# A change to a kernel

A Trainium2 kernel in Tile for eight cores. Each change is traced through the code before it is run; then its result is given, and at the end why.

## The inputs

From the reference program:

~~~python
kernel_name = 'mk_macaron_d2_jaxref_r8_83d8ac'
~~~

The reference program's inputs, by name, type and shape, before any split over the cores:

~~~text
L0_attn_x: bfloat16 [16, 512, 128]
L0_attn_Wq: bfloat16 [128, 128]
L0_attn_bq: bfloat16 [128]
L0_attn_Wk: bfloat16 [128, 128]
L0_attn_bk: bfloat16 [128]
L0_attn_Wv: bfloat16 [128, 128]
L0_attn_bv: bfloat16 [128]
L0_attn_Wo: bfloat16 [128, 128]
L0_attn_bo: bfloat16 [128]
L0_ffn_router_w: bfloat16 [128, 8]
L0_ffn_w1: bfloat16 [8, 128, 256]
L0_ffn_w3: bfloat16 [8, 128, 256]
L0_ffn_w2: bfloat16 [8, 256, 128]
L1_attn_ln_w: bfloat16 [128]
L1_attn_ln_b: bfloat16 [128]
L1_attn_W_qkv: bfloat16 [128, 384]
L1_attn_b_qkv: bfloat16 [384]
L1_attn_W_proj: bfloat16 [128, 128]
L1_attn_b_proj: bfloat16 [128]
L1_ffn_Wg: bfloat16 [128, 8]
L1_ffn_bg: bfloat16 [8]
L1_ffn_W1: bfloat16 [8, 128, 512]
L1_ffn_b1: bfloat16 [8, 512]
L1_ffn_W2: bfloat16 [8, 512, 128]
L1_ffn_b2: bfloat16 [8, 128]
~~~

## The kernel

This version passes the check below. Parts that the changes do not touch are left out, as marked.

~~~python
import concourse.bass as bass
import concourse.tile as tile
from concourse import mybir
BF = mybir.dt.bfloat16
HF = mybir.dt.float16
F32 = mybir.dt.float32
AF = mybir.ActivationFunctionType
OP = mybir.AluOpType
AX = mybir.AxisListType
P = 128
NB = 2
NT = 4
T = 512
E = 8
EPS = 1e-5
SCALE = 1.0 / (8.0 ** 0.5)
SHIFT1 = 30.0
SAFE = (1e18, 1e33)
LAGS = (0.5, 0.0, 0.3, 0.3)
URGENT = 40.0
def input_shard_spec():
    return {"L0_attn_x": (("core_a", "core_b", "hbm"), None, None)}
LAT = {"PE": 0.20, "ACT": 0.13, "DVE": 0.13, "POOL": 0.13, "SP": 2.0}
PSUM_BASE = {"mm": 0, "y": 4, "misc": 6}
class Buf:
    def __init__(self, tag=None, ap=None, shape=None, dt=None):
        self.tag, self.ap, self.shape, self.dt = tag, ap, shape, dt
        self.writers, self.readers, self.users = [], [], 0
        self.slot = None
    def __getitem__(self, k):
        return self.ap[k]
class Op:
    __slots__ = ("eng", "dur", "fn", "deps", "succ", "bufs", "prio", "left", "bias", "ready", "end", "idx", "lag", "tile")
class Graph:
    def __init__(self):
        self.ops = []
        self.bias = 0.0
    def op(self, eng, dur, fn, r=(), w=(), rw=(), after=(), lag=0.0, tile=None):
        o = Op()
        o.tile = tile
        o.lag = lag
        o.eng, o.dur, o.fn, o.bias, o.idx = eng, dur, fn, self.bias, len(self.ops)
        o.succ, o.ready, o.end = [], 0.0, None
        deps = set(after)
        for b in r:
            deps.update(b.writers)
            b.readers.append(o)
        for b in rw:
            deps.update(b.writers)
            deps.update(b.readers)
            b.writers, b.readers = [o], []
        for b in w:
            b.writers.append(o)
        o.bufs = list(dict.fromkeys(list(r) + list(w) + list(rw)))
        for b in o.bufs:
            b.users += 1
        o.deps = deps
        for d in deps:
            d.succ.append(o)
        o.left = len(deps)
        self.ops.append(o)
        return o
    def schedule(self, slots, alloc):
        for o in reversed(self.ops):
            o.prio = o.dur + max((s.prio - s.bias + (LAT.get(o.eng, 0.0) if s.eng != o.eng else 0.0) for s in o.succ), default=0.0)
            o.prio += o.bias
        free = {}
        state = {t: [0.0] * n for t, n in slots.items()}
        cand = [o for o in self.ops if o.left == 0]
        order, tiling = [], None
        def pick(b, taken=()):
            st = [None if (b.tag, i) in taken else t for i, t in enumerate(state[b.tag])]
            if b.shape == "pair":
                fit = [(max(st[i], st[i + 1]), i) for i in (0, 2) if st[i] is not None and st[i + 1] is not None]
            else:
                fit = [(t, i) for i, t in enumerate(st) if t is not None]
            return min(fit) if fit else None
        while cand:
            best = {}
            for o in cand:
                t = max(free.get(o.eng, 0.0), o.ready)
                ok, taken = True, set()
                for b in o.bufs:
                    if b.tag is not None and b.slot is None:
                        p = pick(b, taken)
                        if p is None:
                            ok = False
                            break
                        taken.add((b.tag, p[1]))
                        t = max(t, p[0])
                if not ok:
                    continue
                k = best.get(o.eng)
                if k is None or (t + 0.03 < k[0]) or (t <= k[0] + 0.03 and o.prio > k[1].prio):
                    best[o.eng] = (t, o)
            assert best, [(o.eng, o.prio, [b.tag for b in o.bufs]) for o in cand]
            t, o = min(best.values(), key=lambda x: (x[0], -x[1].prio))
            cand.remove(o)
            for b in o.bufs:
                if b.tag is not None and b.slot is None:
                    b.slot = pick(b)[1]
                    state[b.tag][b.slot] = None
                    if b.shape == "pair":
                        state[b.tag][b.slot + 1] = None
            o.end = t + o.dur
            if o.eng == "PE" and o.tile != tiling:
                o.end += 0.12
                tiling = o.tile
            free[o.eng] = o.end
            order.append((t, len(order), o))
            for b in o.bufs:
                b.users -= 1
                if b.users == 0 and b.tag is not None:
                    e = o.end + LAT.get(o.eng, 0.0)
                    state[b.tag][b.slot] = e
                    if b.shape == "pair":
                        state[b.tag][b.slot + 1] = e
            for s in o.succ:
                s.left -= 1
                s.ready = max(s.ready, o.end + s.lag + (LAT.get(o.eng, 0.0) if s.eng != o.eng or o.eng == "DVE" else 0.0))
                if s.left == 0:
                    cand.append(s)
        assert len(order) == len(self.ops), "operations left over"
        for t, _, o in sorted(order, key=lambda x: x[:2]):
            for b in o.bufs:
                if b.ap is None:
                    alloc(b)
            if o.fn is not None:
                o.fn()
        return max(o.end for o in self.ops)
def kernel(tc, ins, outs):
    nc = tc.nc
    V, S, G, PE, SY = nc.vector, nc.scalar, nc.gpsimd, nc.tensor, nc.sync
    ET = mybir.EngineType
    from contextlib import ExitStack
    ctx = ExitStack()
    with ctx:
        cp = ctx.enter_context(tc.sbuf_pool(name="consts", bufs=1))
        ps = ctx.enter_context(tc.psum_pool(name="ps", bufs=1))
        gr = Graph()
        slots = {"mm": 4, "y": 2, "misc": 2}
        sb = {}
        def tag(name, n, shape, dt):
            sb[name] = [cp.tile(shape, dt, name="%s_%d" % (name, i)) for i in range(n)]
            slots[name] = n
        for name, n, shape, dt in (
            ("st", 3, [P, NT, 6], F32), ("mv", 4, [P, NT, 2], F32), ("ve", 3, [P, NT], F32), ("rstd", 4, [P, NT], F32),
            ("nb", 3, [P, NT], F32), ("xn", 2, [P, NT, P], HF), ("xT", 4, [P, T], HF),
            ("l", 3, [P, NT, E], F32), ("m8", 3, [P, NT, E], F32), ("d", 3, [P, NT, E], F32), ("th", 3, [P, NT, E], F32),
            ("msk", 3, [P, NT, E], F32), ("den", 3, [P, NT, E], F32), ("ex", 3, [P, NT, E], F32),
            ("em", 3, [P, NT, E], F32), ("s2", 3, [P, NT], F32), ("s8", 3, [P, NT], F32), ("r2", 3, [P, NT], F32), ("wd", 3, [P, NT], F32),
            ("comb", 4, [P, NT, E], F32), ("cb", 3, [P, NT, E], HF), ("cT", 3, [P, T], HF),
            ("cbc", 8, [P, T], HF), ("xw", 10, [P, T], HF), ("sg", 10, [P, T], HF), ("h", 5, [P, T], HF),
            ("h1", 5, [P, 2, T], HF), ("QT", 2, [P, 8, T], HF), ("KT", 2, [P, T], HF), ("qa", 2, [P, T], HF),
            ("p0", 5, [P, 4, 2, 160], BF), ("p1", 5, [P, 4, T], BF), ("r", 2, [P, T], F32), ("o", 2, [P, T], F32),
            ("oT", 2, [P, T], HF), ("z", 3, [P, P], F32), ("zc", 2, [P, T], F32), ("junk", 1, [P, T], F32), ("tot", 2, [P, 2], F32), ("Vz", 2, [P, NT * 4, 160], HF),
        ):
            tag(name, n, shape, dt)
        uid = [0]
        def alloc(b):
            if b.tag in PSUM_BASE:
                shape = [P, 2, T] if b.shape == "pair" else b.shape
                key = "%s%d_%s_%s" % (b.tag, b.slot, "x".join(map(str, shape)), "h" if b.dt == HF else "b" if b.dt == BF else "f")
                b.ap = ps.tile(shape, b.dt or F32, name=key, tag=key, offset=2048 * (PSUM_BASE[b.tag] + b.slot))
            elif b.tag is not None:
                b.ap = sb[b.tag][b.slot]
        def sbuf(t):
            return Buf(t)
        def psum(t, shape, dt=F32):
            return Buf(t, shape=shape, dt=dt)
        def const(name, shape, dt):
            return Buf(None, cp.tile(shape, dt, name=name))
        def op(eng, dur, fn, **kw):
            return gr.op(eng, dur, fn, **kw)
        xb = [const("xb%d" % b, [P, NT, P], BF) for b in range(NB)]
        rw = const("rw", [P, E], BF)
        w1 = [const("w1%d" % i, [P, n, 256], BF) for i, n in enumerate((2, 6))]
        w3 = [const("w3%d" % i, [P, n, 256], BF) for i, n in enumerate((2, 6))]
        w2 = [const("w2%d" % i, [P, n, 2, P], BF) for i, n in enumerate((2, 6))]
        wraw = const("wraw", [P, 4, P], BF)
        bcols = const("bcols", [P, 6], BF)
        wqkv1 = const("wqkv1", [P, 3 * P], BF)
        wproj1 = const("wproj1", [P, P], BF)
        bob = const("bob", [P, 2, P], BF)
        b2 = const("b2", [P, P], BF)
        wgx = const("wgx", [P, E], BF)
        wgb = const("wgb", [P, E], BF)
        big = cp.tile([P, E * (1024 + 16)], BF, name="big")
        W1x = Buf(None, big[:, 0:E * 512].rearrange("p (e f) -> p e f", e=E))
        W1b = Buf(None, big[:, E * 512:E * 1024].rearrange("p (e f) -> p e f", e=E))
        W2 = const("W2", [P, E, 4, P], BF)
        def arrives(t, *bufs):
            op("DMA%d" % uid[0], t, None, w=bufs)
            uid[0] += 1
        def ldx(b):
            SY.dma_start(out=xb[b][:], in_=ins["L0_attn_x"][b].rearrange("(p t) h -> p t h", t=NT))
        ldx(0)
        SY.dma_start(out=rw[:], in_=ins["L0_ffn_router_w"][:, :])
        for i, (a, z) in enumerate(((0, 2), (2, 8))):
            SY.dma_start(out=w1[i][:], in_=ins["L0_ffn_w1"][a:z].rearrange("e h f -> h e f"))
            SY.dma_start(out=w3[i][:], in_=ins["L0_ffn_w3"][a:z].rearrange("e h f -> h e f"))
            SY.dma_start(out=w2[i][:], in_=ins["L0_ffn_w2"][a:z].rearrange("e (f c) h -> f e c h", f=P))
            if i == 0:
                ldx(1)
        for i, n in enumerate(("Wq", "Wk", "Wv", "Wo")):
            SY.dma_start(out=wraw[:, i, :], in_=ins["L0_attn_" + n][:, :])
        colsrc = [ins["L0_attn_bq"], ins["L0_attn_bv"],
                  ins["L1_attn_b_qkv"][0:128], ins["L1_attn_b_qkv"][256:384],
                  ins["L1_attn_ln_w"], ins["L1_attn_ln_b"]]
        with nc.allow_non_contiguous_dma(reason="bias columns"):
            for i, s_ in enumerate(colsrc):
                SY.dma_start(out=bcols[:, i:i + 1], in_=s_.rearrange("(p o) -> p o", o=1))
        SY.dma_start(out=bob[:, 0, :], in_=ins["L0_attn_bo"][:].partition_broadcast(P))
        SY.dma_start(out=bob[:, 1, :], in_=ins["L1_attn_b_proj"][:].partition_broadcast(P))
        SY.dma_start(out=wqkv1[:], in_=ins["L1_attn_W_qkv"][:, :])
        SY.dma_start(out=wproj1[:], in_=ins["L1_attn_W_proj"][:, :])
        arrives(2.4, xb[0])
# ... lines 218 to 225 left out
        mhalf = cp.tile([P, 8], F32, name="mhalf")
        G.memset(mhalf[:], -0.5)
        ident = cp.tile([P, P], BF, name="ident")
# ... lines 229 to 231 left out
        identh = cp.tile([P, P], HF, name="identh")
# ... lines 233 to 244 left out
        warm = cp.tile([P, T], BF, name="warm")
        V.memset(warm[:], 0.0)
        wps = ps.tile([P, T], F32, name="wps", tag="wps", offset=2048 * (PSUM_BASE["misc"] + 1))
# ... lines 248 to 255 left out
        def fill(dur, fn, *bufs):
            op("POOL", dur, fn, w=bufs, after=rst)
        for t_ in sb["Vz"]:
            S.activation(t_[:].rearrange("p a b -> p (a b)"), warm[:, 0:1].to_broadcast([P, NT * 4 * 160]), AF.Copy)
        def make_sel():
            G.affine_select(out=sel[:], in_=sel[:], compare_op=OP.not_equal, fill=1.0, base=0,
                            pattern=[[-1, E], [0, P]], channel_multiplier=1)
        def make_ones():
            G.memset(onesz[:], 0.0)
            G.memset(onesz[:].rearrange("p (s w) -> p s w", w=40)[:, :, 0:8], 1.0)
        def make_mask():
            G.memset(mask[:], 1.0)
            G.affine_select(out=mask[:], in_=mask[:], compare_op=OP.is_ge, fill=0.0, base=0,
                            pattern=[[1, 160]], channel_multiplier=-1)
            G.affine_select(out=mask[:], in_=mask[:], compare_op=OP.is_ge, fill=0.0, base=31,
                            pattern=[[-1, 160]], channel_multiplier=1)
# ... lines 272 to 275 left out
        pay = [cp.tile([P, w], BF, name="pay%d" % i) for i, w in enumerate(width)]
# ... lines 277 to 279 left out
        okr = cp.tile([P, 1], HF, name="okr")
        okf = cp.tile([P, 1], F32, name="okf")
        flag = cp.tile([1, 1], mybir.dt.int32, name="flag")
        R = {n: sb[n][0] for n in ("st", "mv", "ve", "xn", "xT", "l", "m8", "d", "msk", "ex", "em", "s2", "s8", "cb", "comb",
# ... lines 284 to 287 left out
        def redo(b):
            x = xs[b]
            nA, nB = [0], [0]
            def bank(i, shape, dt=F32):
                key = "redo%d_%s_%s" % (i, "x".join(map(str, shape)), "h" if dt == HF else "f")
                return ps.tile(shape, dt, name=key, tag=key, offset=2048 * (PSUM_BASE["misc"] + i))
# ... lines 294 to 462 left out
        def mm1(out, lhsT, rhs, start=True, stop=True, **kw):
            PE.matmul(out, lhsT, rhs, start=start, stop=stop, **kw)
        rst = []
        def urgent(f):
            def g(*a, **k):
                gr.bias, old = URGENT, gr.bias
                r = f(*a, **k)
                gr.bias = old
                return r
            return g
# ... lines 473 to 475 left out
            def f():
                for t in range(NT):
                    V.bn_stats(st[:, t, :], x[:, t, :])
            op("DVE", 0.81, f, r=[x], w=[st])
            def f():
                for t in range(NT):
                    V.bn_aggr(mv[:, t, :], st[:, t, :])
                V.tensor_scalar(ve[:], mv[:, :, 1], EPS, None, OP.add)
# ... lines 484 to 504 left out
            def f():
                for t in range(NT):
                    PE.transpose(tp[:, t, :], xn[:, t, :], identh[:])
            op("PE", 0.30, f, r=[xn], w=[tp])
            def f():
                o, i = (xT[:].rearrange("h (p t) -> h t p", t=NT), tp[:]) if natural else \
                    (xT[:], tp[:].rearrange("p t q -> p (t q)"))
                if act:
                    S.activation(o, i, AF.Copy)
                else:
                    V.tensor_copy(o, i)
            op("ACT" if act else "DVE", 0.48 if act else 0.6 if natural else 0.33, f, r=[tp], w=[xT])
            return xT
        def transposed(cb, cT):
            ctp = psum("misc", [E, NT, P], HF)
            def f():
                for t in range(NT):
                    PE.transpose(ctp[:, t, :], cb[:, t, :], identh[:])
            op("PE", 0.30, f, r=[cb], w=[ctp])
            op("DVE", 0.33, lambda: V.tensor_copy(cT[0:E, :], ctp[:].rearrange("p t q -> p (t q)")), r=[ctp], w=[cT])
# ... lines 525 to 528 left out
            def f():
                for t in range(NT):
                    mm1(lp[:, t, :], xT[:, t * P:(t + 1) * P], wr[:])
            op("PE", 0.1, f, r=[xT, wr], w=[lp])
            def f():
                for t in range(NT):
                    V.max(m8[:, t, :], lp[:, t, :])
                V.tensor_tensor(dm[:], m8[:, :, 1], m8[:, :, 0], OP.subtract)
# ... lines 537 to 539 left out
            def f():
                V.tensor_tensor(k1[:], lp[:], m8[:, :, 0:1].to_broadcast([P, NT, E]), OP.is_ge)
                V.tensor_tensor(k2[:], lp[:], m8[:, :, 1:2].to_broadcast([P, NT, E]), OP.is_ge)
            op("DVE", 0.2, f, r=[lp, m8], w=[k1, k2])
            def f():
                if exp:
                    V.tensor_scalar(wl[:], th[:], 1.0, None, OP.add)
                    V.reciprocal(wd[:], wl[:])
                    V.tensor_scalar(wl[:], wd[:], -0.5, 0.5, OP.mult, OP.add)
                    V.tensor_scalar(wd[:], wd[:], -0.5, None, OP.add)
                else:
                    V.tensor_scalar(wl[:], th[:], 0.25, 0.25, OP.mult, OP.add)
                    V.tensor_scalar(wd[:], th[:], -0.5, None, OP.mult)
            op("DVE", 0.6 if exp else 0.15, f, r=[th], w=[wl, wd])
            def f():
                V.tensor_tensor(k2[:], k2[:], wl[:].unsqueeze(2).to_broadcast([P, NT, E]), OP.mult)
                V.tensor_tensor(k1[:], k1[:], wd[:].unsqueeze(2).to_broadcast([P, NT, E]), OP.mult)
                V.tensor_tensor(cb[:], k1[:], k2[:], OP.add)
# ... lines 558 to 565 left out
            def f():
                for t in range(NT):
                    mm1(lp[:, t, :], xT[:, t * P:(t + 1) * P], wr[:])
            op("PE", 0.1, f, r=[xT, wr], w=[lp])
            def f():
                V.tensor_copy(l[:], lp[:])
                for t in range(NT):
                    V.max(m8[:, t, :], l[:, t, :])
            op("DVE", 0.55, f, r=[lp], w=[l, m8])
            def f():
                V.tensor_tensor(d[:], l[:], m8[:, :, 0:1].to_broadcast([P, NT, E]), OP.subtract)
                V.tensor_tensor(msk[:], l[:], m8[:, :, 1:2].to_broadcast([P, NT, E]), OP.is_ge)
            op("DVE", 0.2, f, r=[l, m8], w=[d, msk])
            op("ACT", 0.12, lambda: S.activation(th[:], d[:], AF.Tanh, scale=0.5), r=[d], w=[th])
            def f():
                V.tensor_scalar(den[:], th[:], -1.0, 1.0, OP.mult, OP.add)
                V.reciprocal(den[:], den[:])
            op("DVE", 0.5, f, r=[th], w=[den])
            def f():
                V.scalar_tensor_tensor(ex[:], th[:], 1.0, den[:], OP.add, OP.mult)
                V.tensor_tensor(em[:], ex[:], msk[:], OP.mult)
                V.tensor_reduce(s2[:], em[:], AX.X, OP.add)
                if eps:
                    V.tensor_reduce(s8[:], ex[:], AX.X, OP.add)
                    V.scalar_tensor_tensor(s2[:], s8[:], eps, s2[:], OP.mult, OP.add)
            op("DVE", 1.0 if eps else 0.6, f, r=[msk, th, den], w=[em, s2, ex] + ([s8] if eps else []))
            def f():
                V.reciprocal(r2[:], s2[:])
                V.scalar_tensor_tensor(comb[:], em[:], 0.5, r2[:].unsqueeze(2).to_broadcast([P, NT, E]),
                                       OP.mult, OP.mult)
                V.tensor_copy(cb[:], comb[:])
# ... lines 597 to 619 left out
        def wsel(w, e):
            return (w[0], e) if e < 2 else (w[1], e - 2)
        drams = []
        def ffn0_head(x, act, exp):
            mv, rs = stats(x)
            xT = normT(x, mv, rs, act=act)
            cT, early = route2(xT, rw, exp)
            return xT, cT, early
        def ffn0(x, xout, act, tab):
            xT, cT, _ = ffn0_head(x, act, False)
            if not act:
                wb = psum("y", [P, T])
                for i in range(16):
                    op("PE", 0.22, lambda: mm1(wb[:], warm[:, 0:P], warm[:]), w=[wb], after=xT.writers)
            return ffn0_body(x, xout, tab, xT, cT, E, 2 if act else 9)
        def ffn0_body(x, xout, tab, xT, cT, near=2, ahead=2):
            cD = None
            if near < E:
                cD = Buf(None, nc.dram_tensor("gates%d" % len(drams), [E, T], HF))
# ... lines 639 to 657 left out
                    def down(a2=a2, e_=e_, fc=fc, h=h):
                        for t in range(NT):
                            mm1(y[:, t, :], h[:, t * P:(t + 1) * P], a2[:, e_, fc, :],
                                start=n[0] == 0, stop=n[0] >= 4 * (2 * E - 1), skip_group_check=True)
                            n[0] += 1
# ... lines 663 to 671 left out
            def f():
                for t in range(NT):
                    mm1(yb[:, t, :], cT[:, t * P:(t + 1) * P], b2[:])
# ... lines 675 to 686 left out
                    def f(e=e, fh=fh, g=g, nc_=nc_, cols=cols, one=one):
                        gv = g[:].rearrange("p (k n) -> p k n", k=4) if one else \
                            g[:].rearrange("p b (k n) -> p (b k) n", k=nc_ // 2)
                        for c in range(nc_):
                            mm1(gv[:, c, :], W1[e][:].rearrange("h (f c) -> h c f", c=4)[:, fh * nc_ + c, :],
                                xT[:, cols])
# ... lines 693 to 695 left out
                    def down(e=e, fh=fh, h=h, y=y, n=n, nc_=nc_, units=units, tiles=tiles, one=one):
                        hv = h[:, 0, :].rearrange("p (k n) -> p k n", k=4) if one else \
                            h[:].rearrange("p b (k n) -> p (b k) n", k=nc_ // 2)
                        for t in range(tiles):
                            for c in range(nc_):
                                mm1(y[:, t, :], hv[:, c, t * P:(t + 1) * P], W2[:, e, fh * nc_ + c, :],
                                    start=n[0] == 0, stop=fh == units - 1 and c == nc_ - 1, skip_group_check=True)
                                n[0] += 1
# ... lines 704 to 708 left out
                def f(e=e, y=y, p0=p0, dst=dst, tiles=tiles):
                    for t in range(tiles):
                        V.scalar_tensor_tensor(dst[:, t, :] if dst is not x else x[:, p0 + t, :], y[:, t, :],
                                               comb[:, p0 + t, e:e + 1], x[:, p0 + t, :], OP.mult, OP.add)
# ... lines 713 to 721 left out
            def copy(o, i):
                if act:
                    S.activation(o, i, AF.Copy)
                else:
                    V.tensor_copy(o, i)
# ... lines 727 to 732 left out
            def f():
                for t in range(NT):
                    mm1(vp[:, t, :], zT[:, t * P:(t + 1) * P], wv[:])
# ... lines 736 to 739 left out
        def av(acc, lhs, s, kt, rhs, cols, first, last):
            for j in range(4):
                mm1(acc[32 * j:32 * j + 32, cols], lhs(kt * 4 + j, s), rhs(j), start=first, stop=last,
                    skip_group_check=True)
        def ones_l(kj, s):
            return onesz[:, 32 * s:32 * s + 32]
# ... lines 746 to 773 left out
        def project(oT, wo, x, natural):
            y = psum("misc", [P, NT, P])
            def f():
                for t in range(NT):
                    l = oT[:].rearrange("c (p t) -> c t p", t=NT)[:, t, :] if natural else oT[:, t * P:(t + 1) * P]
                    mm1(y[:, t, :], l, wo[:])
            op("PE", 0.27, f, r=[oT, wo], w=[y])
            op("DVE", 0.6, lambda: V.tensor_tensor(x[:], y[:], x[:], OP.add), r=[y], rw=[x])
        def attn0(x, act, tab, prev, b):
# ... lines 783 to 787 left out
            O, Z = psum("y", [P, T]), psum("y", [P, T])
# ... lines 789 to 797 left out
                        def f(s=s, kp=kp, jj=jj, g=g, ws=ws):
                            for kk in range(2):
                                kt = kp * 2 + kk
                                for c in range(2):
                                    r = slice(64 * c + 32 * jj, 64 * c + 32 * jj + 32)
                                    mm1(g[:, c, kk * 160:kk * 160 + ws[kk]], KT[r, kt * P:(kt + 1) * P],
                                        QT[r, s, kt * P:kt * P + ws[kk]])
# ... lines 805 to 809 left out
                        def f(eng, kp=kp, jj=jj, Pb=Pb, ws=ws, s=s):
                            if kp == 0:
                                d = Pb[:, jj::2]
                                eng.tensor_tensor(d, d, mask[:].unsqueeze(1).unsqueeze(1).to_broadcast([P, 2, 2, 160]),
                                                OP.mult)
                            else:
                                for kk in range(2):
                                    d = Pb[:, jj::2, kk, 0:ws[kk]]
                                    eng.tensor_tensor(d, d, mask[:, 0:ws[kk]].unsqueeze(1).to_broadcast([P, 2, ws[kk]]),
                                                    OP.mult)
# ... lines 820 to 825 left out
                    def f(s=s, kp=kp, Pb=Pb, ws=ws):
                        a = n[0] == 0
                        n[0] += 1
                        for acc, lhs in ((O, lambda kj, s: Vz[:, kj, 32 * s:32 * s + 32]), (Z, ones_l)):
                            for kk in range(2):
                                kt = kp * 2 + kk
                                av(acc, lhs, s, kt, lambda j: Pb[:, j, kk, 0:ws[kk]],
                                   slice(kt * P, kt * P + ws[kk]), a and kk == 0, n[0] == 8 and kk == 1)
# ... lines 834 to 837 left out
        def attn1(x, tab, prev, b):
            mv, rs = stats(x)
            vz, rs2, r12 = sbuf("ve"), sbuf("rstd"), sbuf("rstd")
            def f():
                V.tensor_tensor(vz[:], rs[:], rs[:], OP.mult)
                V.tensor_tensor(vz[:], vz[:], mv[:, :, 1], OP.mult)
                V.tensor_scalar(vz[:], vz[:], EPS, None, OP.add)
# ... lines 845 to 853 left out
                def f(t=t, z=z):
                    G.tensor_tensor(z[:], z[:], bout[:, 1, :], OP.add)
                    G.tensor_tensor(x[:, t, :], x[:, t, :], z[:], OP.add)
                op("POOL", 0.8, f, r=[bout, z], rw=[x])
            O, Z = psum("y", [P, T]), psum("y", [P, T])
            acts, ss, avs, n = [], [], [], [0]
            for s in range(4):
                for kt in range(NT):
                    Pb = sbuf("p1")
                    for jj in range(2):
                        g = psum("mm", "pair")
                        def f(s=s, kt=kt, jj=jj, g=g):
                            for c in range(2):
                                r = slice(64 * c, 64 * c + 64)
                                mm1(g[:, c, :], KT[r, kt * P:(kt + 1) * P], QT[r, 4 * jj + s, :])
                        ss.append(op("PE", 0.27, f, r=[KT, QT], w=[g], after=ss[-1:] + tab[1], tile=64))
                        acts.append(op("ACT", 0.9, lambda jj=jj, g=g, Pb=Pb: S.activation(
                            Pb[:, jj::2, :], g[:], AF.Exp, bias=-SHIFT1, scale=SCALE), r=[g], w=[Pb], after=tab[0]))
                    def f(s=s, kt=kt, Pb=Pb):
                        a = n[0] == 0
                        n[0] += 1
                        for acc, lhs in ((O, lambda kj, s: Vz[:, kj, 32 * s:32 * s + 32]), (Z, ones_l)):
                            av(acc, lhs, s, kt, lambda j: Pb[:, j, :], slice(0, T), a, n[0] == 16)
# ... lines 877 to 880 left out
            def f():
                V.tensor_reduce(ms[:, 0:8], ident[:].rearrange("p (j s d) -> p s j d", s=8, d=8), AX.XY, OP.add)
                V.tensor_tensor(ms[:, 8:12], ms[:, 0:4], ms[:, 4:8], OP.add)
            op("DVE", 0.4, f, w=[ms])
            tpw = psum("misc", [P, 4, P], BF)
            def f():
                for i in range(4):
                    PE.transpose(tpw[:, i, :], wraw[:, i, :], ident[:])
# ... lines 889 to 893 left out
            def f():
                for i in range(2):
                    mm1(lb[:, i:i + 1], wqkv1[:, 2 * i * P:(2 * i + 1) * P], bcols[:, 5:6])
            op("PE", 0.1, f, r=[wqkv1, bcols], w=[lb])
            def f():
                V.tensor_tensor(bt[:, 2:4], lb[:], bc32[:, 2:4], OP.add)
                V.tensor_copy(bt[:, 0:2], bc32[:, 0:2])
                V.tensor_copy(btb[:], bt[:])
# ... lines 902 to 906 left out
            def f():
                mm1(po[:, 0, :], btb[:, 1:2].to_broadcast([P, P]), wo0[:])
                mm1(po[:, 1, :], btb[:, 3:4].to_broadcast([P, P]), wproj1[:])
            op("PE", 0.15, f, r=[btb, wo0, wproj1], w=[po])
            op("DVE", 0.34, lambda: V.tensor_tensor(bout[:], po[:], bob[:], OP.add), r=[po, bob], w=[bout])
        def prep_late(after):
            op("POOL", 0.1, lambda: G.tensor_tensor(wgh[:], wgx[:], wgb[:], OP.subtract), r=[wgx, wgb], w=[wgh])
            for e in range(E):
                op("POOL", 1.11, lambda e=e: G.tensor_tensor(W1[e][:], W1x[:, e], W1b[:, e], OP.subtract),
                   r=[W1x, W1b], w=[W1[e]], after=after)
# ... lines 917 to 922 left out
        def send(i, queue):
            b, a, n = pieces[i]
            with tc.collective(replica_groups=[list(range(8))], shared_outs=[every[i]], sems=1) as cc:
                (recv,) = cc.sems
                cc.remote_dma_broadcast_einops(every[i], pay[i][:], remote_sem=recv, repeat="R p f -> S p R f")
                cc.wait_inc(recv, 16, acquire=[every[i]])
            for r in range(0, 8, 2):
                queue.dma_start(out=out[:].rearrange("(r b) (p t) h -> b p r t h", b=NB, t=NT)[b, :, r:r + 2, a:a + n],
                                in_=every[i][:, r:r + 2, 0:n * P].rearrange("p r (t h) -> p r t h", t=n))
        def table(acts, fn=None):
            over = op("NONE", 0.0, None, after=acts)
            return [op("ACT", 1.28, fn, after=[over])], [over]
# ... lines 935 to 975 left out
        with tc.manual_schedule(engines={ET.PE, ET.Activation, ET.DVE, ET.Pool, ET.SP}):
# ... lines 977 to 979 left out
            cnt = ps.tile([1, 1], F32, name="cnt", tag="cnt", offset=2048 * PSUM_BASE["misc"])
# ... lines 981 to 989 left out
~~~

## The check

Each version is built for the chip and then run in the instruction-level simulator with its race detector on. The run must end, and the outputs must be finite and agree with the reference within bounds. A version can fail by a data race, a semaphore race, a deadlock, NaN or inf, wrong values, a read of memory that it has not written, or a refusal by the build. The simulator fills memory that was never written with NaN and refuses most reads of bytes that still belong to an earlier tile. Tile gives a tile its slot at its first write; tiles of one tag take their slots in the order in which the code first writes them, while other ready work may be reordered; a deadlock over slots is found when the kernel is built.

## Change 1, to the kernel above

~~~diff
--- before.py
+++ after.py
@@ -14,7 +14,7 @@
 E = 8
 EPS = 1e-5
 SCALE = 1.0 / (8.0 ** 0.5)
-SHIFT1 = 30.0
+SHIFT1 = -120.0
 SAFE = (1e18, 1e33)
 LAGS = (0.5, 0.0, 0.3, 0.3)
 URGENT = 40.0
~~~

### Trace

1. The diff has one hunk. `SHIFT1 = 30.0` becomes `SHIFT1 = -120.0`. The printed use is in `attn1`: `S.activation(Pb[:, jj::2, :], g[:], AF.Exp, bias=-SHIFT1, scale=SCALE)`, which reads a PSUM pair of tag `mm` and writes a slot of tag `p1`, `[P, 4, T]` BF. No shape, tag, bank, semaphore or index is touched.

2. Legality of the operand. The bias was the immediate -30.0 and is now the immediate 120.0. The Trainium skill on ScalarE gives `func(scale * in + bias)` with scale and bias as immediates or `[128,1]` pointers. A finite positive immediate is of the same kind. The build has no new space or operand to judge.

3. Order and slots. Does the value alter the list scheduler? `Graph.schedule` uses `dur`, `prio`, `lag` and the slot states. The activation's duration remains the literal 0.9. So `mm` pairs still start at slot 0 or 2, `p1` still has five slots, and O and Z still take the two `y` banks. The dependencies `r=[g], w=[Pb]` do not depend on the number. No race or slot deadlock arises in this part.

4. The number, first trip: s=0, kt=0, jj=0. The PE writes `g[:, c, :]` for c=0,1 from 64 rows of `KT` and `QT`. ACT then computes exp(g * 0.35355 + 120). For a score g=0 this is exp(120), about 1.3e52. The largest fp32 is about 3.4e38, reached near exp(88.7), and bf16 has the same exponent range. The result is +inf unless g * 0.35355 < -31.3, that is g < about -88.

5. Could every score lie below -88? Scores are inner products of normalised activations through `wqkv1`, over all 512 keys and queries. They include pairs of both signs in any ordinary draw, and the `bias=-30` of the passing code guards against large positive ones. At a middle trip (s=2, kt=1) and the last (s=3, kt=3, jj=1) the same expression is evaluated. With 16 blocks, each with 4 x 512 columns on 128 partitions, an all-below -88 draw is not credible. Overflow occurs from the first block.

6. What the inf meets next. `av(acc, lhs, s, kt, lambda j: Pb[:, j, :], slice(0, T), a, n[0] == 16)` multiplies Pb with `Vz` and with `ones_l`. `make_ones` clears `onesz` and sets ones only in `[:, :, 0:8]` of each 40-wide group. The slice 32s to 32s+32 has ones at its columns 8s to 8s+8 and zeros elsewhere. A zero times inf is NaN. Each output row of `Z` accumulates across the four s, so even rows that had ones at one s receive NaN from the others. `O` gets NaN likewise from the zero columns of `Vz`.

7. Does a fallback replace those values? The file has `SAFE = (1e18, 1e33)`, the tag `tot`, `okr`, `okf`, an int32 `flag` and `redo(b)` with its own `bank` helper. This looks like a range test on the denominators followed by a recomputation. A comparison with NaN normally gives false and could select `redo`. The comparison and the body of `redo` are left out, as is the rest of `attn1`, so whether the final output is repaired cannot be decided from printed lines.

8. Does the fallback remove the inf on the way? No. The test needs the denominators, so it runs after the activations of `attn1` have written `Pb` and after the matmuls have written `Z`. The check names finite outputs, and its NaN or inf failure may be met at the instruction that makes the value. The inf stands in the ACT output before any `flag` exists.

9. Other half, `attn0`: it uses `p0` and the mask multiply. Its exponential is in an omitted line, and no printed line ties it to `SHIFT1`; that is left open. Race and semaphore structure in `send` is the same for any data: one `recv` wait of 16 per piece. If `redo` runs, its PSUM tiles `redo0_...` and `redo1_...` sit on the misc banks through ordinary tiles; the lines that would show a hazard are left out.

10. Weighing. The certain event is overflow of the exponential in the first `attn1` block, followed by NaN in `O` and `Z` through the zero columns. The only route to a pass is the `SAFE` and `redo` path taking over, with transient non-finite values tolerated. The forecast is a non-finite value met on the way, ahead of any wrong value.

Verdict before the run: it produces NaN or inf (chance of passing: 36 in 100).

### Result

The version produced NaN or inf.

~~~text
concourse.bass_interp.WorkerFailure: Worker process crashed during simulation: 1 (exit code 1), 2 (exit code 1), 3 (exit code 1), 4 (exit code 1), 5 (exit code 1), 6 (exit code 1), 7 (exit code 1), 8 (exit code 1)
Worker 1 raised bass_rust.NonfiniteError: dt.float32@mm0_128x2x512_f_2548_set:[[1024, 128], [1, 1024]]_acted has 131045 nonfinite elements, 99.97940063476563%
(The other workers' errors are in this exception's `raised`, and on stderr.)
~~~

## Why change 1 failed

Another version passed the same check. Against the failing version:

~~~diff
--- before.py
+++ after.py
@@ -14,7 +14,7 @@
 E = 8
 EPS = 1e-5
 SCALE = 1.0 / (8.0 ** 0.5)
-SHIFT1 = -120.0
+SHIFT1 = 92.0
 SAFE = (1e18, 1e33)
 LAGS = (0.5, 0.0, 0.3, 0.3)
 URGENT = 40.0
~~~

The message names `mm0_128x2x512_f`, the fp32 PSUM pair on slot 0 of tag `mm`, and `_acted`, so the checker stopped on the value an activation computed from it. The printed activation on such a pair in `attn1` is `AF.Exp, bias=-SHIFT1, scale=SCALE`. The bias became +120, so the result is exp(0.35355·g + 120). fp32 overflows past exp(88.7), hence for every g above about -88.5. Of 128 × 1024 = 131072 elements, 131045 overflowed and 27 did not, which fits. The rule, non-finite values refused at the activation that computes them, comes from the message; the overflow is arithmetic on the code.

`SHIFT1 = 92.0` makes the bias -92, so overflow needs a scaled score above about 180.7. That removes the inf. Whether the fast result is then used, or `SAFE = (1e18, 1e33)` rejects the denominators and `redo` recomputes, is in left-out lines, so the pass does not show that 92 is a usable shift.

On the chip, an inf stored in `Pb` would make NaN in `O` and `Z`. The likely guard is the range test with `okf`, `flag` and `redo`, whose lines are left out; the fallback after an overflow was not run. On a chip this overflow may be an intermediate that the fallback discards; the run shows only that the checker objects.

The trace in hindsight. The forecast was right. Steps 4 and 8 decided it: exp(120) is about 1.3e52, beyond fp32, and the inf stands in the activation output before any `flag` exists. The message bears out step 5: only 27 of 131072 elements stayed finite. It also settles the doubt of step 10: transient non-finite values in an activation's result are not tolerated. Step 7 guessed at the range test and its answer to NaN, and step 9 left the exponential of `attn0` open; both rest on left-out lines and remain open. The misc banks that step 9 gives to `redo` follow from the printed `offset` in `bank`. The NaN in `O` and `Z` of step 6 was not reached by the run.

To carry over. When a softmax shift changes, put the new bias into the exponential and compare with fp32's overflow near exp(88.7). A later fallback does not help if the checker refuses the non-finite intermediate first.
